# A change to a kernel

A Trainium2 kernel in Tile for eight cores. Each change is traced through the code before it is run; then its result is given, and at the end why.

## The kernel

This version passes the check below. Parts that the changes do not touch are left out, as marked.

~~~python
import numpy as np
import ml_dtypes
from contextlib import ExitStack
import concourse.bass as bass
import concourse.tile as tile
from concourse import mybir
F32 = mybir.dt.float32
BF = mybir.dt.bfloat16
ALU = mybir.AluOpType
AF = mybir.ActivationFunctionType
AX = mybir.AxisListType
P = 128
def input_shard_spec():
    return {"L0_attn_x": (("core_a", "core_b", "hbm"), None, None)}
def _const_bf():
    i = np.arange(P)
    maskq = np.where(i[None, :] > i[:, None], -30000.0, 0.0)
    same = (i[:, None] // 32) == (i[None, :] // 32)
# ... lines 19 to 23 left out
    perm = np.zeros((P, 2, 2, P))
# ... lines 25 to 50 left out
def kernel(tc, ins, outs):
    nc = tc.nc
    V, S, G, T, SY = nc.vector, nc.scalar, nc.gpsimd, nc.tensor, nc.sync
# ... lines 54 to 57 left out
    cb_d = nc.inline_tensor(cb_np, name="cbf")
# ... lines 59 to 62 left out
    with tc.tile_pool(name="sb", bufs=1) as sb, tc.tile_pool(name="wk", bufs=2) as wk, es:
        made = {}
        def st(shape, dt, name):
            if name not in made:
                made[name] = sb.tile(shape, dt, name=name)
            return made[name]
# ... lines 69 to 73 left out
        def phase(**tags):
            close_phase()
            ph_["n"] += 1
            ph_["stack"] = ExitStack()
            ph_["ps"] = ph_["stack"].enter_context(
                tc.tile_pool(name=f"ps{ph_['n']}", bufs=1, space=bass.MemoryType.PSUM, reuse_waits="tile"))
            ph_["tags"] = tags
        def bank(name, tag="b", dt=F32):
            return ph_["ps"].tile([P, 512 if dt == F32 else 1024], dt, name=name, tag=tag, bufs=ph_["tags"][tag])
        es.enter_context(tc.manual_schedule(engines={ET.Activation, ET.PE, ET.DVE}))
        es.callback(close_phase)
        phase(b=8)
# ... lines 86 to 99 left out
        f0_gate = st([P, 8], BF, "f0_gate")
# ... lines 101 to 106 left out
        rows = st([1, 128 + 8], BF, "rows")
        SY.dma_start(out=rows[:, 0:128], in_=ins["L0_ffn_shared_b"][:].unsqueeze(0))
        SY.dma_start(out=rows[:, 128:136], in_=ins["L1_ffn_gate_b"][:].unsqueeze(0))
        W1, W2, B2 = [], [], []
# ... lines 111 to 115 left out
        lw = st([P, 5, P], BF, "lw")
        nw = st([P, 1], BF, "nw")
# ... lines 118 to 130 left out
        SY.dma_start(out=nw[:], in_=ins["L1_attn_norm_w"][:].unsqueeze(1))
        f1_gate = st([P, 8], BF, "f1_gate")
        SY.dma_start(out=f1_gate[:], in_=ins["L1_ffn_gate_w"][:, :])
# ... lines 134 to 140 left out
        G.memset(onesb[:], 1.0)
        ones = onesb[0:1, :]
        identt = st([P, P], BF, "identt")
        G.affine_select(out=identt[:], in_=onesb[:], pattern=[[-1, P]], compare_op=ALU.is_equal, fill=0.0,
                        base=0, channel_multiplier=1)
        ident = identt[:]
        keep = st([P, P], BF, "keep")
# ... lines 148 to 153 left out
        S.preload_act_table_set("natural_log_exp_and_others")
        def stats_a(x, i, name):
            mv = st([P, 2, 2], F32, name + "mv")
            b6 = wk.tile([P, 6], F32, name=f"{name}b6{i}", tag="b6", bufs=4)
            V.bn_stats(out=b6[:], in_=x[:, i, :])
            V.bn_aggr(out=mv[:, i, :], in_=b6[:])
            return mv
        def rsqrt(mv, i, name, scale=1.0, bias=None):
            rs = st([P, 2], F32, name + "rs")
            ln_ = wk.tile([P, 1], F32, name=f"{name}ln{i}", tag="ln_", bufs=4)
            S.activation(out=ln_[:], in_=mv[:, i, 1:2], func=AF.Ln, scale=scale, bias=eps5 if bias is None else bias)
            S.activation(out=rs[:, i:i + 1], in_=ln_[:], func=AF.Exp, scale=-0.5)
            return rs
        def warm(n, tag="b"):
            ph_["w"] = ph_.get("w", 0) + 1
            d = bank(f"warm{ph_['w']}", tag)
            for _ in range(n):
                T.matmul(d[:], lhsT=ident, rhs=W1[0][:, 0, :], start=True, stop=True, skip_group_check=True)
        def transposes(name, srcs, tag="b"):
            pt = bank(name, tag, BF)
            for k, s_ in enumerate(srcs):
                T.transpose(out=pt[:, k * P:(k + 1) * P], in_=s_, identity=ident)
            return pt
        qb = st([P, 2, 16, 32], BF, "qb")
        kb = st([P, 2, 4, 32], BF, "kb")
        wc = st([96, 352], BF, "wc")
        vau = st([P, 2, 4, 9], BF, "vau")
        V.memset(wc[:], 0.0)
        V.memset(qb[:], 0.0)
        G.memset(kb[:], 0.0)
        G.memset(kb[:, :, :, 24:25], 1.0)
# ... lines 185 to 190 stand in the diff
        S.copy(out=xT[:], in_=pxt[:, 0:256])
        pw = bank("pw")
        T.matmul(pw[:, 0:96], lhsT=ident, rhs=wa[:], start=True, stop=False)
        T.matmul(pw[:, 0:96], lhsT=negj[:], rhs=wa[:], start=False, stop=True)
        wah = st([P, 96], BF, "wah")
        wal = st([P, 96], BF, "wal")
# ... lines 197 to 201 left out
        G.tensor_copy(out=qd, in_=q4)
        G.tensor_copy(out=wc[64:96, 128:160].rearrange("p (g d) -> p g d", g=4), in_=k4[:, :, :, 0])
        G.tensor_copy(out=wc[64:96, 320:352].rearrange("p (g d) -> p g d", g=4), in_=k4[:, :, :, 1])
        V.tensor_copy(out=wah[:], in_=pw[:, 0:96])
        V.tensor_copy(out=qsd[:, :, :, 0::2], in_=q4[:, :, :, 1::2])
        V.tensor_tensor(out=wal[:], in0=pw[:, 0:96], in1=wah[:], op=ALU.subtract)
        V.tensor_copy(out=qsd[:, :, :, 1::2], in_=q4[:, :, :, 0::2])
        V.tensor_copy(out=ksd[:, :, 0::2], in_=k4[:, :, 1::2, 0])
        V.tensor_copy(out=ksd[:, :, 1::2], in_=k4[:, :, 0::2, 0])
        pqa = bank("pqa")
# ... lines 212 to 217 left out
        V.tensor_copy(out=qah[:], in_=pqa[0:96, 0:256])
        V.tensor_tensor(out=qal[:], in0=pqa[0:96, 0:256], in1=qah[:], op=ALU.subtract)
# ... lines 220 to 223 left out
        for i in range(2):
            V.tensor_scalar(out=cst[:, i, :], in0=cf[:, 16 * i:16 * i + 16], scalar1=rs0[:, i:i + 1], scalar2=None, op0=ALU.mult)
        for i in range(2):
            pq = bank(f"pq{i}")
            pqs.append(pq)
            T.matmul(pq[:, 0:352], lhsT=qah[:, i * P:(i + 1) * P], rhs=wc[:], start=True, stop=False)
            T.matmul(pq[:, 0:352], lhsT=qal[:, i * P:(i + 1) * P], rhs=wc[:], start=False, stop=True)
        def rope_mul(i):
            V.tensor_tensor(
                out=rot[:, i].rearrange("p c (h d) -> p c h d", d=8),
                in0=pqs[i][:, 0:320].rearrange("p (c h d) -> p c h d", c=2, d=8),
                in1=cst[:, i, :].rearrange("p (c d) -> p c d", c=2).unsqueeze(2).to_broadcast([P, 2, 20, 8]),
                op=ALU.mult)
        def rope_add(i):
            V.tensor_tensor(out=rr[:, i], in0=rot[:, i, 0, :], in1=rot[:, i, 1, :], op=ALU.add)
            rq = rr[:, i, 0:128].rearrange("p (h d) -> p h d", d=8)
            rk = rr[:, i, 128:160].rearrange("p (h d) -> p h d", d=8)
            S.copy(out=kb[:, i, :, 0:16].rearrange("p h (c d) -> p h c d", c=2),
                   in_=rk.unsqueeze(2).to_broadcast([P, 4, 2, 8]))
            S.copy(out=qb[:, i, :, 0:24].rearrange("p h (c d) -> p h c d", c=3)[:, :, 0::2, :],
                   in_=rq.unsqueeze(2).to_broadcast([P, 16, 2, 8]))
            S.activation(out=vau[:, i, :, 0:8], in_=pqs[i][:, 320:352].rearrange("p (g d) -> p g d", g=4),
                         func=AF.Copy, scale=rs0[:, i:i + 1])
            return rq, rk
        def low_terms(i, rq, rk):
            V.tensor_tensor(out=kb[:, i, :, 16:24], in0=rk, in1=kb[:, i, :, 0:8], op=ALU.subtract)
            V.tensor_tensor(out=qb[:, i, :, 8:16], in0=rq, in1=qb[:, i, :, 0:8], op=ALU.subtract)
# ... lines 251 to 258 left out
        def q_transpose(name, with_k):
            pts = [bank(f"{name}{jj}", "b", BF) for jj in range(2)]
            pkt = bank(name + "k", "b", BF) if with_k else None
            for i in range(2):
                if with_k:
                    T.transpose(out=pkt[:, i * P:(i + 1) * P], in_=kb[:, i].rearrange("p g c -> p (g c)"), identity=ident)
                for j in range(4):
                    T.transpose(out=pts[j // 2][:, (j % 2) * 256 + i * P:(j % 2) * 256 + (i + 1) * P],
                                in_=qb[:, i, 4 * j:4 * j + 4, :].rearrange("p g c -> p (g c)"), identity=ident)
            if with_k:
                V.tensor_copy(out=kT[:], in_=pkt[:, 0:256])
            for jj in range(2):
                (S.copy if jj else V.tensor_copy)(
                    out=qT[:, 2 * jj:2 * jj + 2], in_=pts[jj][:, 0:512].rearrange("p (j t) -> p j t", j=2))
        q_transpose("qTp", True)
        xp = st([P, 2, P], F32, "xp")
        for i in range(2):
            G.tensor_tensor(out=xp[:, i, :], in0=x0[:, i, :], in1=boutb[:], op=ALU.add)
        x1 = st([P, 2, P], F32, "x1")
        flag = st([1, 1], mybir.dt.int32, "flag")
        def attn0(check):
            phase(po=2, s=6)
            pos = [bank(f"po{i}", "po") for i in range(2)]
            o_ps = [po[:, 0:144].rearrange("p (h d) -> p h d", d=9) for po in pos]
            units = [(p, g) for p in range(3) for g in range(4)]
            pTs, masks = {}, {}
            def scores(u):
                p, g = u
                s2 = bank(f"s{p}{g}", "s")
                r = slice(32 * g, 32 * g + 32)
# ... lines 289 to 293 left out
                pT = pTs[u] = wk.tile([P, 512], BF, name=f"pT{p}{g}", tag="pT", bufs=12)
                S.activation(out=pT[:], in_=s2[:], func=AF.Exp, scale=float(8 ** -0.5))
                if p < 2:
                    v_ = pT[:].rearrange("p (j i t) -> p j i t", j=2, i=2)[:, :, 0, :]
                else:
                    v_ = pT[:].rearrange("p (j t) -> p j t", j=4)
                masks[u] = (v_, 2 if p < 2 else 4)
            def mask(u):
                v_, n = masks[u]
                V.tensor_tensor(out=v_, in0=v_, in1=keep[:].unsqueeze(1).to_broadcast([P, n, P]), op=ALU.mult)
            def values(u):
                p, g = u
                pT = pTs[u]
                first = u == (0, 0)
                for jj in range(2 if p < 2 else 4):
                    h = 4 * g + jj + (2 * p if p < 2 else 0)
                    if p < 2:
                        b = 2 * jj * P
                        T.matmul(o_ps[0][:, h, :], lhsT=pT[:, b:b + P], rhs=vau[:, 0, g, :],
                                 start=first and jj == 0, stop=True, skip_group_check=True)
                        T.matmul(o_ps[1][:, h, :], lhsT=pT[:, b + P:b + 256], rhs=vau[:, 0, g, :],
                                 start=first and jj == 0, stop=False, skip_group_check=True)
                    else:
# ... lines 317 to 334 stand in the diff
                px[i] = bank(f"px{i}", "s")
                T.matmul(px[i][:, 0:P], lhsT=oT[:, i, :], rhs=wout[:], start=True, stop=True)
            def residual(i):
                V.tensor_tensor(out=x1[:, i, :], in0=px[i][:, 0:P], in1=xp[:, i, :], op=ALU.add)
            U = units
            for k in range(6):
                scores(U[k])
            for k in range(0, 12, 2):
                mask(U[k])
                if k == 8:
                    finish(0)
                mask(U[k + 1])
# ... lines 347 to 349 left out
                    scores(U[k + 6])
                    scores(U[k + 7])
                if k == 8:
                    project(0)
            residual(0)
# ... lines 355 to 362 stand in the diff
            ok = st([P, 2, 32], F32, "ok")
            rs_ = rsum[:].rearrange("p i h -> p (i h)")
            V.tensor_scalar(out=ok[:, 0], in0=rs_, scalar1=1e-30, scalar2=None, op0=ALU.is_gt)
# ... lines 366 to 374 stand in the diff
            maskb = c_("maskq").unsqueeze(1).to_broadcast([P, 4, P])
            for kind, (qi, ki) in enumerate([(0, 0), (1, 1), (1, 0)]):
                for g in range(4):
                    sc = bank(f"sc{kind}{g}")
                    r = slice(32 * g, 32 * g + 24)
                    o = sc[:].rearrange("p (j k) -> p j k", j=4)
                    if kind < 2:
                        T.matmul(o, lhsT=ident, rhs=maskb, start=True, stop=False, skip_group_check=True)
                    for j in range(4):
                        T.matmul(o[:, j, :], lhsT=qT[r, j, qi * P:(qi + 1) * P], rhs=kT[r, ki * P:(ki + 1) * P],
                                 start=(kind == 2), stop=True, skip_group_check=True)
                    V.tensor_reduce(out=mx[:, kind, g, :], in_=o, axis=AX.X, op=ALU.max)
            qb4 = qb[:].rearrange("p i (j g) c -> p i g j c", g=4)
            V.tensor_scalar(out=qb4[:, 0, :, :, 24], in0=mx[:, 0], scalar1=-1.0, scalar2=None, op0=ALU.mult)
            V.tensor_tensor(out=mx[:, 1], in0=mx[:, 1], in1=mx[:, 2], op=ALU.max)
# ... lines 390 to 396 stand in the diff
            hT = st([P, 256], BF, f"hT{l}")
            hlT = st([P, 256], BF, f"hlT{l}")
            rs = st([P, 2], F32, f"f{l}rs")
            def evict(dst, pt, i):
                if l == 0:
                    V.tensor_copy(out=dst[:, i * P:(i + 1) * P], in_=pt[:, 0:P])
                else:
                    V.tensor_copy(out=dst[:].rearrange("p (q m) -> p q m", q=2)[:, :, 64 * i:64 * i + 64],
                                  in_=pt[:, 0:P].rearrange("p (m q) -> p q m", q=2))
            def norm(i):
                m_, r_ = mv[:, i, 0:1], rs[:, i:i + 1]
                V.tensor_scalar(out=hh[:, i, :], in0=x[:, i, :], scalar1=m_, scalar2=r_, op0=ALU.subtract, op1=ALU.mult)
                G.tensor_scalar(out=hf[:, i, :], in0=x[:, i, :], scalar1=m_, scalar2=r_, op0=ALU.subtract, op1=ALU.mult)
                G.tensor_tensor(out=hl[:, i, :], in0=hf[:, i, :], in1=hh[:, i, :], op=ALU.subtract)
# ... lines 411 to 417 stand in the diff
                S.preload_act_table_set("gelu_and_others")
            evict(hT, transposes(f"ph{l}0", [hh[:, 0, :]], "y"), 0)
            norm(1)
# ... lines 421 to 460 stand in the diff
                py = bank(f"py{l}{e}{i}", "y")
                for c in range(4):
                    T.matmul(py[:, 0:P], lhsT=hs[c // 2][:, c % 2, i * P:(i + 1) * P], rhs=W2[l][:, e, c, :],
# ... lines 464 to 486 stand in the diff
                    pb1 = bank("pb1", "h", BF)
                    for l in range(2):
# ... lines 489 to 534 stand in the diff
            for i in range(2):
                rs = rsqrt(mv, i, "o")
            def scaled(i):
                V.scalar_tensor_tensor(out=x2[:, i], in0=acc[:, i], scalar=mv[:, i, 0:1], in1=gb[:, 0, :],
                                       op0=ALU.subtract, op1=ALU.mult)
            def added(i):
                V.scalar_tensor_tensor(out=x2[:, i], in0=x2[:, i], scalar=rs[:, i:i + 1], in1=x1b[:, i],
                                       op0=ALU.mult, op1=ALU.add)
            return x2, scaled, added
# ... lines 544 to 556 stand in the diff
            mv = stats_a(x2, 0, "c")
            added(1)
            stats_a(x2, 1, "c")
            for i in range(2):
                rx = rsqrt(mv, i, "cx", 1.0 + 1e-6, eps11)
            for i in range(2):
                rz = rsqrt(mv, i, "c")
            pts = []
# ... lines 565 to 576 stand in the diff
            va2 = st([P, 2, 16, 9], BF, "va2")
# ... lines 578 to 584 stand in the diff
                exs.append(ex)
# ... lines 586 to 614 stand in the diff
                    if n < 4:
                        m = 32 * (n + 1)
                        T.matmul(o, lhsT=pqk[0:m, 0, 128:256], rhs=vflat[0][0:m], start=True, stop=True)
                    else:
# ... lines 619 to 666 stand in the diff
                                   scalar=float(128 ** -0.5), in1=cf[:, 32:50].rearrange("p (i n) -> p i n", i=2)[:, :, 0:8],
                                   op0=ALU.mult, op1=ALU.add)
            lm = st([P, 2], F32, "lm")
# ... lines 670 to 684 stand in the diff
                G.tensor_tensor(out=xg[:, i], in0=z[:, i], in1=x2[:, i], op=ALU.add)
            gT = st([8, 256], BF, "gT")
            ao = st([P, 2, P], BF, "ao")
            aoT = st([P, 2, P], BF, "aoT")
# ... lines 689 to 722 stand in the diff
                             rhs=gT[:, i * P:(i + 1) * P], start=True, stop=True)
                S.copy(out=pgs[:, a:b, :].rearrange("p n t -> p (n t)"), in_=pG[:, 0:(b - a) * P])
                return i, a, b
# ... lines 726 to 776 stand in the diff
        rv = nc.values_load(flag[0:1, 0:1], min_val=0, max_val=P)
        with tc.If(rv < P):
            row_max()
            ffn1(*attn1(*ffn0(*attn0(False), False)))
            close_phase()
        every = st([P, 8, 256], BF, "every")
        with tc.collective(replica_groups=[list(range(8))], shared_outs=[every[:]], sems=1) as cc:
            (recv,) = cc.sems
            inc = cc.remote_dma_broadcast_einops(every[:], mine[:].rearrange("p i d -> p (i d)"), remote_sem=recv,
                                                 repeat="R p f -> S p R f")
            cc.wait_inc(recv, inc, acquire=[every[:]])
        SY.dma_start(out=out.rearrange("b (p q) d -> p b (q d)", q=2), in_=every[:])
~~~

## The check

Each version is built for the chip and then run in the instruction-level simulator with its race detector on. The run must end, and the outputs must be finite and agree with the reference within bounds. A version can fail by a data race, a semaphore race, a deadlock, NaN or inf, wrong values, a read of memory that it has not written, or a refusal by the build. The simulator fills memory that was never written with NaN and refuses most reads of bytes that still belong to an earlier tile. Tile gives a tile its slot at its first write; tiles of one tag take their slots in the order in which the code first writes them, while other ready work may be reordered; a deadlock over slots is found when the kernel is built. The race detector takes semaphore waits and drains, with what follows from them, as order. Queue order serves between TensorE's matmuls and transposes, except in the row-tile case below; on another engine it does not order a compute instruction's write after an earlier compute instruction's read, whatever the distance. It also counts as data races, when nothing orders them, two engines on one PSUM bank and 32-partition quadrant, reads included; two matmuls from different row tiles of one tiling mode into one bank and quadrant; and two Pool instructions in which different Q7 cores both read or both write the same 16 partitions, the cores being counted from each operand's start partition. A wait on an engine's compute instruction covers its earlier compute instructions. Most reads of SBUF or PSUM bytes last written under another tensor's name are refused, padding included.

## Change 1, to the kernel above

~~~diff
--- before.py
+++ after.py
@@ -185,6 +185,9 @@
         G.memset(vau[:], 1.0)
         G.affine_select(out=keep[:], in_=onesb[:], pattern=[[1, P]], compare_op=ALU.is_ge, fill=0.0,
                         base=0, channel_multiplier=-1)
+        keep64 = st([P, 64], BF, "keep64")
+        for h in range(2):
+            G.tensor_copy(out=keep64[64 * h:64 * h + 64, :], in_=keep[64 * h:64 * h + 64, 64 * h:64 * h + 64])
         pxt = transposes("pxt", [x0[:, 0, :], x0[:, 1, :]])
         xT = st([P, 256], BF, "xT")
         mv0 = [stats_a(x0, i, "a") for i in range(2)][0]
@@ -317,18 +320,14 @@
                         T.matmul(o_ps[1][:, h, :], lhsT=pT[:, jj * P:(jj + 1) * P], rhs=vau[:, 1, g, :],
                                  start=False, stop=True, skip_group_check=True)
             rsum = st([P, 2, 16], F32, "rsum")
-            rec = st([P, 2, 16], F32, "rec")
             ob = st([P, 2, P], BF, "ob")
             oT = st([P, 2, P], BF, "oT")
             px = [None, None]
             mv = [None]
             def finish(i):
-                V.reciprocal(out=rec[:, i, :], in_=o_ps[i][:, :, 8])
+                V.tensor_copy(out=rsum[:, i, :], in_=o_ps[i][:, :, 8])
                 V.tensor_tensor(out=ob[:, i, :].rearrange("p (h d) -> p h d", d=8), in0=o_ps[i][:, :, 0:8],
-                                in1=rec[:, i, :].unsqueeze(2).to_broadcast([P, 16, 8]), op=ALU.mult)
-            def save_sum(i):
-                if check:
-                    V.tensor_copy(out=rsum[:, i, :], in_=o_ps[i][:, :, 8])
+                                in1=rsum[:, i, :].unsqueeze(2).to_broadcast([P, 16, 8]), op=ALU.divide)
             def project(i):
                 pt = transposes(f"pot{i}", [ob[:, i, :]], "s")
                 (V.tensor_copy if i else S.copy)(out=oT[:, i, :], in_=pt[:, 0:P])
@@ -355,8 +354,6 @@
             mv = stats_a(x1, 0, "f0")
             finish(1)
             project(1)
-            save_sum(0)
-            save_sum(1)
             return mv, residual
         def sums_ok():
             rsum = made["rsum"]
@@ -366,9 +363,11 @@
             V.scalar_tensor_tensor(out=ok[:, 1], in0=rs_, scalar=1e30, in1=ok[:, 0], op0=ALU.is_lt, op1=ALU.mult)
             okb = st([P, 1], BF, "okb")
             V.tensor_reduce(out=okb[:], in_=ok[:, 1], axis=AX.X, op=ALU.min)
-            pf = bank("pfl", "y")
+            return okb
+        def count_ok(okb):
+            pf = bank("pfl", "m")
             T.matmul(pf[0:1, 0:1], lhsT=okb[:], rhs=onesb[:, 0:1], start=True, stop=True)
-            V.tensor_copy(out=flag[:], in_=pf[0:1, 0:1])
+            return pf
         def row_max():
             phase(b=8)
             mx = st([P, 3, 4, 4], F32, "mx")
@@ -390,7 +389,7 @@
             V.tensor_scalar(out=qb4[:, 1, :, :, 24], in0=mx[:, 1], scalar1=-1.0, scalar2=None, op0=ALU.mult)
             q_transpose("qTm", False)
         b1T = st([P, 2, 32], F32, "b1T")
-        def ffn_front(l, x, gate_w, mv, residual, fill):
+        def ffn_front(l, x, gate_w, mv, residual, fill, after_gate):
             hh = st([P, 2, P], BF, f"hh{l}")
             hl = st([P, 2, P], BF, f"hl{l}")
             hf = st([P, 2, P], F32, f"hf{l}")
@@ -411,7 +410,7 @@
             rsqrt(mv, 0, f"f{l}")
             norm(0)
             residual(1)
-            phase(y=2, h=6)
+            phase(y=2, h=5, m=1)
             stats_a(x, 1, f"f{l}")
             rsqrt(mv, 1, f"f{l}")
             if l == 0:
@@ -421,40 +420,47 @@
             fill()
             evict(hT, transposes(f"ph{l}1", [hh[:, 1, :]], "y"), 1)
             early = [ffn_w1(l, hT, 0)]
-            early.append(ffn_w1(l, hT, 1))
             for i in range(2):
                 evict(hlT, transposes(f"pl{l}{i}", [hl[:, i, :]], "y"), i)
-            pg = bank(f"pg{l}", "y")
-            lg = pg[:, 0:16].rearrange("p (i e) -> p i e", i=2)
-            for i in range(2):
-                c = slice(i * P, (i + 1) * P)
-                T.matmul(lg[:, i], lhsT=hT[:, c], rhs=gate_w[:], start=True, stop=False)
-                if l == 1:
-                    T.matmul(lg[:, i], lhsT=ones, rhs=rows[:, 128:136], start=False, stop=False)
-                T.matmul(lg[:, i], lhsT=hlT[:, c], rhs=gate_w[:], start=False, stop=True)
             top = st([P, 2, 8], F32, f"top{l}")
             lgs = st([P, 2, 8], F32, f"lgs{l}")
-            V.tensor_copy(out=lgs[:], in_=lg)
-            for i in range(2):
-                V.max(out=top[:, i, :], in_=lgs[:, i])
+            def gate():
+                pg = bank(f"pg{l}", "m")
+                lg = pg[:, 0:16].rearrange("p (i e) -> p i e", i=2)
+                for i in range(2):
+                    c = slice(i * P, (i + 1) * P)
+                    T.matmul(lg[:, i], lhsT=hT[:, c], rhs=gate_w[:], start=True, stop=False)
+                    if l == 1:
+                        T.matmul(lg[:, i], lhsT=ones, rhs=rows[:, 128:136], start=False, stop=False)
+                    T.matmul(lg[:, i], lhsT=hlT[:, c], rhs=gate_w[:], start=False, stop=True)
+                V.tensor_copy(out=lgs[:], in_=lg)
+                for i in range(2):
+                    V.max(out=top[:, i, :], in_=lgs[:, i])
+                after_gate(lgs, top)
+            early.append(ffn_w1(l, hT, 1, gate))
             return hT, lgs, top, early
-        def ffn_w1(l, hT, e):
-            hs = []
-            for a in range(2):
-                hE = wk.tile([P, 2, 256], BF, name=f"hE{l}{e}{a}", tag="hE", bufs=8)
-                pH = bank(f"pH{l}{e}{a}", "h")
+        def ffn_w1(l, hT, e, mid=None):
+            hs = [wk.tile([P, 2, 256], BF, name=f"hE{l}{e}{a}", tag="hE", bufs=8) for a in range(2)]
+            pHs = [None, None]
+            def mm(a):
+                pHs[a] = bank(f"pH{l}{e}{a}", "h")
                 for k in range(2):
                     c = 2 * a + k
-                    T.matmul(pH[:, k * 256:(k + 1) * 256], lhsT=W1[l][:, e, c * P:(c + 1) * P], rhs=hT[:], start=True, stop=True)
+                    T.matmul(pHs[a][:, k * 256:(k + 1) * 256], lhsT=W1[l][:, e, c * P:(c + 1) * P], rhs=hT[:], start=True, stop=True)
+            def act(a):
                 for k in range(2):
                     b = b1T[:, l, 4 * e + 2 * a + k:4 * e + 2 * a + k + 1]
-                    if l == 0 or a == 0 or e % 2 == 0:
-                        S.activation(out=hE[:, k, :], in_=pH[:, k * 256:(k + 1) * 256],
-                                     func=AF.Gelu if l == 0 else AF.Relu, bias=b)
+                    o = pHs[a][:, k * 256:(k + 1) * 256]
+                    if l == 0 or a == 0 or e < 3:
+                        S.activation(out=hs[a][:, k, :], in_=o, func=AF.Gelu if l == 0 else AF.Relu, bias=b)
                     else:
-                        V.tensor_scalar(out=hE[:, k, :], in0=pH[:, k * 256:(k + 1) * 256], scalar1=b, scalar2=0.0,
-                                        op0=ALU.add, op1=ALU.max)
-                hs.append(hE)
+                        V.tensor_scalar(out=hs[a][:, k, :], in0=o, scalar1=b, scalar2=0.0, op0=ALU.add, op1=ALU.max)
+            mm(0)
+            mm(1)
+            act(0)
+            if mid is not None:
+                mid()
+            act(1)
             return hs
         def ffn_w2(l, e, hs, comb, acc, dst):
             for i in range(2):
@@ -464,23 +470,32 @@
                              start=(c == 0), stop=(c == 3))
                 V.scalar_tensor_tensor(out=dst[:, i, :], in0=py[:, 0:P], scalar=comb[:, i, e:e + 1],
                                        in1=acc[:, i, :], op0=ALU.mult, op1=ALU.add)
-        def ffn_experts(l, hT, early, comb, acc, dst, hooks):
+        def ffn_experts(l, hT, early, comb, first, acc, dst, hooks):
             hs = list(early)
             for e in range(8):
-                ffn_w2(l, e, hs[e], comb, acc, dst if e == 7 else acc)
+                ffn_w2(l, e, hs[e], comb, first if e == 0 else acc, dst if e == 7 else acc)
                 if len(hs) < 8:
                     hs.append(ffn_w1(l, hT, len(hs)))
-                if e in hooks:
-                    hooks[e]()
-        def comb_T(l, comb):
+                for h in hooks.get(e, ()):
+                    h()
+        def b2_hooks(l, comb, acc):
             cbf = st([P, 2, 8], BF, f"cbf{l}")
-            V.tensor_copy(out=cbf[:], in_=comb[:])
-            pt = bank(f"pct{l}", "y", BF)
-            for i in range(2):
-                T.transpose(out=pt[0:8, i * P:(i + 1) * P], in_=cbf[:, i, :], identity=ident)
             cT = st([8, 256], BF, f"cT{l}")
-            V.tensor_copy(out=cT[:], in_=pt[0:8, 0:256])
-            return cT
+            t = {}
+            def a():
+                V.tensor_copy(out=cbf[:], in_=comb[:])
+            def b():
+                t["p"] = bank(f"pct{l}", "m", BF)
+                for i in range(2):
+                    T.transpose(out=t["p"][0:8, i * P:(i + 1) * P], in_=cbf[:, i, :], identity=ident)
+            def c():
+                V.tensor_copy(out=cT[:], in_=t["p"][0:8, 0:256])
+                t["b"] = bank(f"pb{l}", "m")
+                for i in range(2):
+                    T.matmul(t["b"][:, i * P:(i + 1) * P], lhsT=cT[:, i * P:(i + 1) * P], rhs=B2[l][:], start=True, stop=True)
+            def d():
+                V.tensor_tensor(out=acc[:], in0=acc[:], in1=t["b"][:, 0:256].rearrange("p (i d) -> p i d", i=2), op=ALU.add)
+            return {0: [a], 1: [b], 2: [c], 3: [d]}
         def ffn0(mv, residual, first):
             def fill():
                 if first:
@@ -489,46 +504,55 @@
                         T.transpose(out=pb1[:, l * 32:(l + 1) * 32], in_=b1s[:, l, :], identity=ident[0:32, 0:32])
                     S.copy(out=b1T[:].rearrange("p l c -> p (l c)"), in_=pb1[:, 0:64])
                 warm(3, "h")
-            hT, lg, top, early = ffn_front(0, x1, f0_gate, mv, residual, fill)
             dl = st([P, 2], F32, "dl")
             th = st([P, 2], F32, "th")
             w2m = st([P, 2], F32, "w2m")
             comb = st([P, 2, 8], F32, "comb0")
             m1 = st([P, 2, 8], F32, "m1")
             m2 = st([P, 2, 8], F32, "m2")
-            V.tensor_tensor(out=dl[:], in0=top[:, :, 0], in1=top[:, :, 1], op=ALU.subtract)
-            S.activation(out=th[:], in_=dl[:], func=AF.Tanh, scale=0.5)
-            psh = bank("psh", "y")
+            def after_gate(lg, top):
+                V.tensor_tensor(out=dl[:], in0=top[:, :, 0], in1=top[:, :, 1], op=ALU.subtract)
+                S.activation(out=th[:], in_=dl[:], func=AF.Tanh, scale=0.5)
+                for i in range(2):
+                    V.tensor_scalar(out=m2[:, i], in0=lg[:, i], scalar1=top[:, i, 1:2], scalar2=None, op0=ALU.is_ge)
+                V.tensor_scalar(out=w2m[:], in0=th[:], scalar1=-0.5, scalar2=0.5, op0=ALU.mult, op1=ALU.add)
+                for i in range(2):
+                    V.tensor_scalar(out=m1[:, i], in0=lg[:, i], scalar1=top[:, i, 0:1], scalar2=th[:, i:i + 1],
+                                    op0=ALU.is_ge, op1=ALU.mult)
+                for i in range(2):
+                    V.scalar_tensor_tensor(out=comb[:, i], in0=m1[:, i], scalar=w2m[:, i:i + 1], in1=m2[:, i],
+                                           op0=ALU.add, op1=ALU.mult)
+            hT, lg, top, early = ffn_front(0, x1, f0_gate, mv, residual, fill, after_gate)
+            psh = bank("psh", "m")
             for i in range(2):
                 T.matmul(psh[:, i * P:(i + 1) * P], lhsT=hT[:, i * P:(i + 1) * P], rhs=f0_sw[:], start=True, stop=False)
                 T.matmul(psh[:, i * P:(i + 1) * P], lhsT=ones, rhs=rows[:, 0:128], start=False, stop=True)
             sh = st([P, 2, P], F32, "sh")
+            shh = st([P, 2, P], F32, "shh")
             S.activation(out=sh[:].rearrange("p i d -> p (i d)"), in_=psh[:, 0:256], func=AF.Gelu)
+            V.tensor_scalar(out=shh[:], in0=sh[:], scalar1=0.5, scalar2=None, op0=ALU.mult)
             early.append(ffn_w1(0, hT, 2))
-            for i in range(2):
-                V.tensor_scalar(out=m2[:, i], in0=lg[:, i], scalar1=top[:, i, 1:2], scalar2=None, op0=ALU.is_ge)
-            V.tensor_scalar(out=w2m[:], in0=th[:], scalar1=-0.5, scalar2=0.5, op0=ALU.mult, op1=ALU.add)
-            for i in range(2):
-                V.tensor_scalar(out=m1[:, i], in0=lg[:, i], scalar1=top[:, i, 0:1], scalar2=th[:, i:i + 1],
-                                op0=ALU.is_ge, op1=ALU.mult)
-            for i in range(2):
-                V.scalar_tensor_tensor(out=comb[:, i], in0=m1[:, i], scalar=w2m[:, i:i + 1], in1=m2[:, i],
-                                       op0=ALU.add, op1=ALU.mult)
-            cT = comb_T(0, comb)
-            pb = bank("pb0", "y")
-            for i in range(2):
-                T.matmul(pb[:, i * P:(i + 1) * P], lhsT=cT[:, i * P:(i + 1) * P], rhs=B2[0][:], start=True, stop=True)
             acc = st([P, 2, P], F32, "acc0")
-            V.scalar_tensor_tensor(out=acc[:], in0=sh[:], scalar=0.5, in1=pb[:, 0:256].rearrange("p (i d) -> p i d", i=2),
-                                   op0=ALU.mult, op1=ALU.add)
             x1b = st([P, 2, P], F32, "x1b")
             for i in range(2):
                 G.tensor_tensor(out=x1b[:, i], in0=x1[:, i], in1=gb[:, 1, :], op=ALU.add)
-            def lw_transposes():
-                plw = transposes("plw", [lw[:, k, :] for k in range(5)], "y")
-                V.tensor_copy(out=lwT[:].rearrange("p k d -> p (k d)"), in_=plw[:, 0:640])
-                V.tensor_copy(out=nwf[:], in_=nw[:])
-            ffn_experts(0, hT, early, comb, acc, acc, {2: sums_ok, 3: lw_transposes} if first else {})
+            hooks = b2_hooks(0, comb, acc)
+            if first:
+                t = {}
+                def sums():
+                    t["ok"] = sums_ok()
+                def count():
+                    t["pf"] = count_ok(t["ok"])
+                def store():
+                    V.tensor_copy(out=flag[:], in_=t["pf"][0:1, 0:1])
+                def lw_t():
+                    t["lw"] = transposes("plw", [lw[:, k, :] for k in range(5)], "m")
+                def lw_out():
+                    V.tensor_copy(out=lwT[:].rearrange("p k d -> p (k d)"), in_=t["lw"][:, 0:640])
+                    V.tensor_copy(out=nwf[:], in_=nw[:])
+                for k, f in [(0, sums), (3, count), (4, store), (4, lw_t), (5, lw_out)]:
+                    hooks.setdefault(k, []).append(f)
+            ffn_experts(0, hT, early, comb, shh, acc, acc, hooks)
             S.preload_act_table_set("natural_log_exp_and_others")
             x2 = st([P, 2, P], F32, "x2")
             mv = [stats_a(acc, i, "o") for i in range(2)][0]
@@ -544,13 +568,12 @@
         lwT = st([P, 5, P], BF, "lwT")
         nwf = st([P, 1], F32, "nwf")
         def attn1(x2, scaled, added):
-            phase(b=8)
+            phase(a=4, b=3, l=1)
             z = st([P, 2, P], F32, "z")
             zb = st([P, 2, P], BF, "zb")
             xn = st([P, 2, P], BF, "xn")
             zT = st([P, 2, P], BF, "zT")
             xnT = st([P, 2, P], BF, "xnT")
-            mr = st([P, 2], F32, "mr")
             scaled(0)
             added(0)
             scaled(1)
@@ -565,12 +588,12 @@
             for i in range(2):
                 V.tensor_scalar(out=xn[:, i], in0=x2[:, i], scalar1=mv[:, i, 0:1], scalar2=rx[:, i:i + 1],
                                 op0=ALU.subtract, op1=ALU.mult)
-                pts.append(transposes(f"pxn{i}", [xn[:, i]]))
-            V.scalar_tensor_tensor(out=mr[:], in0=mv[:, :, 0], scalar=-1.0, in1=rz[:], op0=ALU.mult, op1=ALU.mult)
+                pts.append(transposes(f"pxn{i}", [xn[:, i]], "a"))
             for i in range(2):
                 V.tensor_scalar(out=xnT[:, i], in0=pts[i][:, 0:P], scalar1=nwf[:, 0:1], scalar2=None, op0=ALU.mult)
             for i in range(2):
-                S.activation(out=zb[:, i], in_=x2[:, i], func=AF.Identity, scale=rz[:, i:i + 1], bias=mr[:, i:i + 1])
+                V.tensor_scalar(out=zb[:, i], in0=x2[:, i], scalar1=mv[:, i, 0:1], scalar2=rz[:, i:i + 1],
+                                op0=ALU.subtract, op1=ALU.mult)
                 G.tensor_scalar(out=z[:, i], in0=x2[:, i], scalar1=mv[:, i, 0:1], scalar2=rz[:, i:i + 1],
                                 op0=ALU.subtract, op1=ALU.mult)
             pqk = st([P, 2, 256], BF, "pqk")
@@ -578,7 +601,7 @@
             G.memset(va2[:], 1.0)
             pps, exs = [], []
             for i in range(2):
-                pp = bank(f"pp{i}")
+                pp = bank(f"pp{i}", "a")
                 pps.append(pp)
                 T.matmul(pp[:, 0:384], lhsT=xnT[:, i], rhs=lwT[:, 0:3].rearrange("p k d -> p (k d)"), start=True, stop=True)
                 ex = wk.tile([P, 256], F32, name=f"ex{i}", tag="ex")
@@ -586,29 +609,33 @@
                 S.activation(out=ex[:], in_=pp[:, 0:256], func=AF.Exp)
             for i in range(2):
                 S.copy(out=va2[:, i, :, 0:8], in_=pps[i][:, 256:384].rearrange("p (h d) -> p h d", d=8))
-            pzt = transposes("pzt", [zb[:, 0], zb[:, 1]])
-            pm = bank("pm")
+            pzt = transposes("pzt", [zb[:, 0], zb[:, 1]], "b")
+            pm = bank("pm", "l")
             for i in range(2):
                 T.matmul(pm[:, 4 * i:4 * i + 4], lhsT=zb[:, i], rhs=c_("seg"), start=True, stop=True)
                 T.matmul(pm[:, 128 + i * P:128 + (i + 1) * P], lhsT=c_("cum"), rhs=zb[:, i], start=True, stop=True)
+            S.copy(out=zT[:].rearrange("p i t -> p (i t)"), in_=pzt[:, 0:256])
+            mst = st([P, 8], BF, "mst")
             for i in range(2):
                 V.tensor_scalar(out=exs[i][:], in0=exs[i][:], scalar1=1.0, scalar2=None, op0=ALU.min)
                 V.scalar_tensor_tensor(out=pqk[:, i], in0=pps[i][:, 0:256], scalar=0.0, in1=exs[i][:], op0=ALU.max, op1=ALU.add)
-            mst = st([P, 8], BF, "mst")
-            V.tensor_copy(out=mst[:], in_=pm[:, 0:8])
+                if i == 0:
+                    V.tensor_copy(out=mst[:], in_=pm[:, 0:8])
             qTf = st([P, 2, P], BF, "qTf")
             kTf = st([P, 2, P], BF, "kTf")
             qm = st([P, 2, 4, P], BF, "qm")
             hmv = c_("hm").rearrange("p (j t) -> p j t", j=4)
             vflat = [va2[:, i].rearrange("p h d -> p (h d)") for i in range(2)]
+            sbr = st([P, 7, 144], BF, "sbr")
             sbk = st([P, 7, 144], BF, "sbk")
             def qk_transposes(i):
-                pt = transposes(f"pqt{i}", [pqk[:, i, 0:P], pqk[:, i, P:256]])
-                V.tensor_tensor(out=qm[:, i], in0=pt[:, 0:P].unsqueeze(1).to_broadcast([P, 4, P]), in1=hmv, op=ALU.mult)
-                S.copy(out=kTf[:, i], in_=pt[:, P:256])
-                S.copy(out=qTf[:, i], in_=pt[:, 0:P])
+                ptq = transposes(f"ptq{i}", [pqk[:, i, 0:P]], "b")
+                ptk = transposes(f"ptk{i}", [pqk[:, i, P:256]], "b")
+                V.tensor_tensor(out=qm[:, i], in0=ptq[:, 0:P].unsqueeze(1).to_broadcast([P, 4, P]), in1=hmv, op=ALU.mult)
+                S.copy(out=kTf[:, i], in_=ptk[:, 0:P])
+                S.copy(out=qTf[:, i], in_=ptq[:, 0:P])
             def states(q):
-                pst = bank(f"pst{q}")
+                pst = bank(f"pst{q}", "b")
                 nn = 3 if q < 2 else 1
                 for n in range(3 * q, 3 * q + nn):
                     o = pst[:, (n % 3) * 144:(n % 3) * 144 + 144]
@@ -619,48 +646,52 @@
                         m = 32 * (n - 3)
                         T.matmul(o, lhsT=pqk[:, 0, 128:256], rhs=vflat[0], start=True, stop=False)
                         T.matmul(o, lhsT=pqk[0:m, 1, 128:256], rhs=vflat[1][0:m], start=False, stop=True)
-                return pst
-            def states_out(q, pst):
+                S.copy(out=sbr[:, 3 * q:3 * q + nn, :].rearrange("p n c -> p (n c)"), in_=pst[:, 0:nn * 144])
+            def states_out(q):
                 nn = 3 if q < 2 else 1
-                V.tensor_tensor(out=sbk[:, 3 * q:3 * q + nn, :],
-                                in0=pst[:, 0:nn * 144].rearrange("p (n c) -> p n c", n=nn),
+                V.tensor_tensor(out=sbk[:, 3 * q:3 * q + nn, :], in0=sbr[:, 3 * q:3 * q + nn, :],
                                 in1=c_("blk").unsqueeze(1).to_broadcast([P, nn, 144]), op=ALU.mult)
+            aT = [[wk.tile([P, 2, 4, 64], BF, name=f"aT{i}{b}", tag="aT", bufs=4) for b in range(2)] for i in range(2)]
+            pas = {}
+            def lin_scores(i):
+                for b in range(2):
+                    pas[i, b] = bank(f"pa{i}{b}", "a")
+                for h in range(2):
+                    t = slice(64 * h, 64 * h + 64)
+                    for g in (0, 2, 1, 3):
+                        r = slice(32 * g, 32 * g + 32)
+                        T.matmul(pas[i, g // 2][t, (g % 2) * 256:(g % 2) * 256 + 256].rearrange("p (j t) -> p j t", j=4),
+                                 lhsT=kTf[r, i, t], rhs=qm[r, i, :, t], start=True, stop=True,
+                                 skip_group_check=True)
+            def lin_mask(i, b, direct):
+                k64 = keep64[:].unsqueeze(1).to_broadcast([P, 8, 64])
+                dst = aT[i][b][:].rearrange("p g j t -> p (g j) t")
+                src = pas[i, b][:].rearrange("p (x t) -> p x t", t=64)
+                if not direct:
+                    S.copy(out=dst, in_=src)
+                    src = dst
+                V.tensor_tensor(out=dst, in0=src, in1=k64, op=ALU.mult)
             qk_transposes(0)
-            ps0 = states(0)
-            S.copy(out=zT[:].rearrange("p i t -> p (i t)"), in_=pzt[:, 0:256])
+            states(0)
+            pu = bank("pu", "l")
             qk_transposes(1)
-            aT = [[wk.tile([P, 4, P], BF, name=f"aT{i}{g}", tag="aT", bufs=8) for g in range(4)] for i in range(2)]
-            keepb = keep[:].unsqueeze(1).to_broadcast([P, 4, P])
-            def lin_scores(i):
-                for g in range(4):
-                    pa = bank(f"pa{i}{g}")
-                    r = slice(32 * g, 32 * g + 32)
-                    T.matmul(pa[:], lhsT=kTf[r, i, :], rhs=qm[r, i].rearrange("p j t -> p (j t)"), start=True, stop=True)
-                    dst = aT[i][g]
-                    pv = pa[:].rearrange("p (j t) -> p j t", j=4)
-                    if g % 2:
-                        S.copy(out=dst[:], in_=pv)
-                        G.affine_select(out=dst[:], in_=dst[:], pattern=[[0, 4], [1, P]], compare_op=ALU.is_ge,
-                                        fill=0.0, base=0, channel_multiplier=-1)
-                    else:
-                        V.tensor_tensor(out=dst[:], in0=pv, in1=keepb, op=ALU.mult)
             lin_scores(0)
-            pu = bank("pu")
             for i in range(2):
                 T.matmul(pu[:, i * P:(i + 1) * P], lhsT=zT[:, i], rhs=lwT[:, 4], start=True, stop=True)
             T.matmul(pu[:, 256:264], lhsT=lw[:, 4, :], rhs=mst[:], start=True, stop=True)
+            lin_scores(1)
             wst = st([P, 8], BF, "wst")
+            ub = st([P, 2, P], F32, "ub")
             V.tensor_copy(out=wst[:], in_=pu[:, 256:264])
-            ub = st([P, 2, P], F32, "ub")
             S.copy(out=ub[:].rearrange("p i d -> p (i d)"), in_=pu[:, 0:256])
-            states_out(0, ps0)
-            ps1 = states(1)
+            states(1)
+            lin_mask(0, 0, True)
             L = st([P, 2, 9], F32, "L")
             scr = st([P, 2, P], F32, "scr")
-            pl = bank("plg")
+            pl = bank("plg", "b")
             for i in range(2):
                 T.matmul(pl[:, 8 * i:8 * i + 8], lhsT=zT[:, i], rhs=wst[:], start=True, stop=True)
-                V.tensor_tensor_reduce(out=scr[:, i], in0=pm[:, 128 + i * P:128 + (i + 1) * P], in1=ub[:, i],
+                V.tensor_tensor_reduce(out=scr[:, i], in0=ub[:, i], in1=pm[:, 128 + i * P:128 + (i + 1) * P],
                                        scale=cf[:, 50 + i:51 + i], scalar=0.0, op0=ALU.mult, op1=ALU.add,
                                        accum_out=L[:, i, 8:9])
             V.scalar_tensor_tensor(out=L[:, :, 0:8], in0=pl[:, 0:16].rearrange("p (i n) -> p i n", i=2),
@@ -670,15 +701,16 @@
             V.tensor_reduce(out=lm[:], in_=L[:], axis=AX.X, op=ALU.max)
             V.tensor_tensor(out=L[:], in0=L[:], in1=lm[:].unsqueeze(2).to_broadcast([P, 2, 9]), op=ALU.subtract)
             S.activation(out=L[:], in_=L[:], func=AF.Exp)
-            states_out(1, ps1)
-            ps2 = states(2)
-            lin_scores(1)
+            lin_mask(0, 1, False)
+            states(2)
+            states_out(0)
             V.tensor_reduce(out=lm[:], in_=L[:], axis=AX.X, op=ALU.add)
-            V.reciprocal(out=lm[:], in_=lm[:])
+            rec = st([P, 2], F32, "rec")
+            V.reciprocal(out=rec[:], in_=lm[:])
             gbf = st([P, 2, 8], BF, "gbf")
-            V.tensor_tensor(out=gbf[:], in0=L[:, :, 0:8], in1=lm[:].unsqueeze(2).to_broadcast([P, 2, 8]), op=ALU.mult)
+            V.tensor_tensor(out=gbf[:], in0=L[:, :, 0:8], in1=rec[:].unsqueeze(2).to_broadcast([P, 2, 8]), op=ALU.mult)
             gcur = st([P, 2], F32, "gcur")
-            V.tensor_tensor(out=gcur[:], in0=L[:, :, 8], in1=lm[:], op=ALU.mult)
+            V.tensor_tensor(out=gcur[:], in0=L[:, :, 8], in1=rec[:], op=ALU.mult)
             xg = st([P, 2, P], F32, "xg")
             for i in range(2):
                 G.tensor_scalar(out=z[:, i], in0=z[:, i], scalar1=gcur[:, i:i + 1], scalar2=None, op0=ALU.mult)
@@ -689,34 +721,39 @@
             den = st([P, 2, 16], F32, "den")
             pn = [None, None]
             def lin_values(i):
-                pn[i] = bank(f"pn{i}")
+                pn[i] = bank(f"pn{i}", "b")
                 num = pn[i][:, 0:144]
-                if i == 1:
-                    T.matmul(num, lhsT=qTf[:, 1, :], rhs=sbk[:, 3, :], start=True, stop=False, skip_group_check=True)
-                for g in (0, 2, 1, 3):
-                    for j in range(4):
-                        h = 4 * g + j
-                        T.matmul(num[:, 9 * h:9 * h + 9], lhsT=aT[i][g][:, j, :], rhs=va2[:, i, h, :], start=(i == 0),
-                                 stop=True, skip_group_check=True)
+                for h in range(2):
+                    t = slice(64 * h, 64 * h + 64)
+                    inter = 2 * (2 * i + h) - 1
+                    if inter > 0:
+                        T.matmul(num[t, :], lhsT=qTf[:, i, t], rhs=sbk[:, inter, :], start=True, stop=False,
+                                 skip_group_check=True)
+                    for g in range(4):
+                        for j in range(4):
+                            c = 4 * g + j
+                            T.matmul(num[t, 9 * c:9 * c + 9], lhsT=aT[i][g // 2][t, g % 2, j, :], rhs=va2[t, i, c, :],
+                                     start=(inter < 0), stop=True, skip_group_check=True)
             def lin_out(i):
                 nv = pn[i][:, 0:144].rearrange("p (h d) -> p h d", d=9)
                 V.tensor_scalar(out=den[:, i], in0=nv[:, :, 8], scalar1=1e-6, scalar2=None, op0=ALU.add)
-                V.reciprocal(out=den[:, i], in_=den[:, i])
-                V.tensor_scalar(out=den[:, i], in0=den[:, i], scalar1=gcur[:, i:i + 1], scalar2=None, op0=ALU.mult)
                 V.tensor_tensor(out=ao[:, i].rearrange("p (h d) -> p h d", d=8), in0=nv[:, :, 0:8],
-                                in1=den[:, i].unsqueeze(2).to_broadcast([P, 16, 8]), op=ALU.mult)
-                pt = transposes(f"pat{i}", [ao[:, i]])
+                                in1=den[:, i].unsqueeze(2).to_broadcast([P, 16, 8]), op=ALU.divide)
+            def ao_out(i):
+                pt = transposes(f"pat{i}", [ao[:, i]], "b")
                 S.copy(out=aoT[:, i], in_=pt[:, 0:P])
             pgt = bank("pgt", "b", BF)
             for i in range(2):
                 T.transpose(out=pgt[0:8, i * P:(i + 1) * P], in_=gbf[:, i, :], identity=ident)
+            lin_mask(1, 0, True)
             V.tensor_copy(out=gT[:], in_=pgt[0:8, 0:256])
+            lin_mask(1, 1, False)
             lin_values(0)
             pgs = st([P, 10, P], BF, "pgs")
             pg_sb = st([P, 10, P], BF, "pg_sb")
             order = [(0, n) for n in range(3)] + [(1, n) for n in range(7)]
             def gate_rows(i, a, b):
-                pG = bank(f"pG{a}")
+                pG = bank(f"pG{a}", "a")
                 for k in range(a, b):
                     n = order[k][1]
                     T.matmul(pG[:, (k - a) * P:(k - a + 1) * P], lhsT=sel[:, n * P:(n + 1) * P],
@@ -726,51 +763,62 @@
             def gated(i, a, b):
                 V.tensor_tensor(out=pg_sb[:, a:b, :], in0=pgs[:, a:b, :],
                                 in1=qTf[:, i].unsqueeze(1).to_broadcast([P, b - a, P]), op=ALU.mult)
+            states_out(1)
             r0_ = gate_rows(0, 0, 3)
-            lin_out(0)
-            states_out(2, ps2)
-            gated(*r0_)
             r1_ = gate_rows(1, 3, 7)
             r2_ = gate_rows(1, 7, 10)
             lin_values(1)
+            states_out(2)
+            lin_out(0)
+            gated(*r0_)
             gated(*r1_)
+            lin_out(1)
             gated(*r2_)
+            ao_out(0)
             x3 = st([P, 2, P], F32, "x3")
-            pxo = [bank(f"pxo{i}") for i in range(2)]
+            t3 = st([P, 2, P], F32, "t3")
+            pxo = [bank(f"pxo{i}", "a") for i in range(2)]
             def project(i, a, b):
+                o = pxo[i][:, 0:P]
                 for k in range(a, b):
                     n = order[k][1]
-                    T.matmul(pxo[i][:, 0:P], lhsT=pg_sb[:, k, :],
-                             rhs=sbk[:, n, :].rearrange("p (h d) -> p h d", d=9)[:, :, 0:8], start=(k == a), stop=False)
-                T.matmul(pxo[i][:, 0:P], lhsT=aoT[:, i], rhs=lwT[:, 3], start=False, stop=True)
+                    T.matmul(o, lhsT=pg_sb[:, k, :],
+                             rhs=sbk[:, n, :].rearrange("p (h d) -> p h d", d=9)[:, :, 0:8], start=(k == a), stop=(k == b - 1))
+            def attend(i):
+                T.matmul(pxo[i][:, P:256], lhsT=aoT[:, i], rhs=lwT[:, 3], start=True, stop=True)
             def residual(i):
-                V.tensor_tensor(out=x3[:, i], in0=pxo[i][:, 0:P], in1=xg[:, i], op=ALU.add)
+                V.tensor_tensor(out=t3[:, i], in0=pxo[i][:, 0:P], in1=xg[:, i], op=ALU.add)
+                V.scalar_tensor_tensor(out=x3[:, i], in0=pxo[i][:, P:256], scalar=gcur[:, i:i + 1], in1=t3[:, i],
+                                       op0=ALU.mult, op1=ALU.add)
             project(0, 0, 3)
-            lin_out(1)
+            attend(0)
+            ao_out(1)
             residual(0)
             mv3 = stats_a(x3, 0, "f1")
             project(1, 3, 10)
+            attend(1)
             return x3, mv3, residual
         mine = st([P, 2, P], BF, "mine")
         def ffn1(x3, mv, residual):
             x3b = st([P, 2, P], BF, "x3b")
             acc = st([P, 2, P], F32, "acc1")
-            hT, lg, top, early = ffn_front(1, x3, f1_gate, mv, residual, lambda: warm(3, "h"))
-            G.tensor_copy(out=x3b[:], in_=x3[:])
+            x3p = st([P, 2, P], F32, "x3p")
             mask = st([P, 2, 8], F32, "mask1")
-            for i in range(2):
-                V.tensor_scalar(out=mask[:, i], in0=lg[:, i], scalar1=top[:, i, 1:2], scalar2=None, op0=ALU.is_ge)
+            def after_gate(lg, top):
+                for i in range(2):
+                    V.tensor_scalar(out=mask[:, i], in0=lg[:, i], scalar1=top[:, i, 1:2], scalar2=None, op0=ALU.is_ge)
+            def fill():
+                G.tensor_copy(out=x3b[:], in_=x3[:])
+                warm(3, "h")
+            hT, lg, top, early = ffn_front(1, x3, f1_gate, mv, residual, fill, after_gate)
             perm = c_("perm").rearrange("p (a q m) -> p a q m", a=2, q=2)
+            pb = bank("pperm", "m")
+            for q in range(2):
+                for a in range(2):
+                    T.matmul(pb[:, q * P:(q + 1) * P], lhsT=perm[:, a, q, :], rhs=x3b[:, a, :], start=(a == 0), stop=(a == 1))
+            V.tensor_copy(out=x3p[:], in_=pb[:, 0:256].rearrange("p (i d) -> p i d", i=2))
             early.append(ffn_w1(1, hT, 2))
-            cT = comb_T(1, mask)
-            pb = bank("pb1", "y")
-            for q in range(2):
-                o = pb[:, q * P:(q + 1) * P]
-                for a in range(2):
-                    T.matmul(o, lhsT=perm[:, a, q, :], rhs=x3b[:, a, :], start=(a == 0), stop=False)
-                T.matmul(o, lhsT=cT[:, q * P:(q + 1) * P], rhs=B2[1][:], start=False, stop=True)
-            V.tensor_copy(out=acc[:], in_=pb[:, 0:256].rearrange("p (i d) -> p i d", i=2))
-            ffn_experts(1, hT, early, mask, acc, mine, {})
+            ffn_experts(1, hT, early, mask, x3p, acc, mine, b2_hooks(1, mask, acc))
         mvr = attn0(True)
         ffn1(*attn1(*ffn0(*mvr, True)))
         close_phase()
~~~

### Trace

1. Hunks in order.
- `keep64`: new SBUF [P,64] BF, two Pool copies out of `keep`.
- attn0: `rec` dropped, `rsum` now holds the sums, divide replaces reciprocal and multiply; `save_sum` removed.
- `sums_ok` split; `pfl` moves to tag `m`.
- ffn phase becomes `y=2, h=5, m=1`; gate and `ffn_w1` reordered; `after_gate` callbacks added.
- `ffn_experts` takes `first` and hook lists; `b2_hooks` uses `cbf`, `cT` and tag `m`.
- ffn0: `shh` seeds the accumulation; hooks at 0 to 5.
- attn1: phase `a=4, b=3, l=1`; `mr` dropped, `sbr`, `rec`, `t3` added; `aT` becomes 64 by 64 blocks; `pm` and `pu` take tag `l`.
- ffn1: `x3p` from `pperm`, bias through hooks.

2. `keep64`. The `affine_select` on `keep` precedes both copies. h=0 reads rows 0-63, columns 0-63; h=1 rows 64-127, columns 64-127. Each is an upper-triangular block in local indices, so the two halves carry the same mask. All 128 rows are written under the name `keep64`.

3. attn0. `V.tensor_copy(out=rsum[:, i, :], in_=o_ps[i][:, :, 8])` precedes the divide, whose in0 is PSUM and in1 SBUF: only one PSUM tensor input, which the Trainium skill's PSUM page requires. `rsum` is F32, and `rsum[:, i, :]` is broadcast to [P,16,8]. Both halves are written by `finish(0)` and `finish(1)` before `sums_ok`. The name `rec` is later made as [P,2] in attn1; attn0 no longer makes it, so `made` holds only one shape.

4. Tag `m`, one slot, ffn0 with hooks: `pg0`, `psh`, `pct0`, `pb0`, `pfl`, `plw`. `pg0` is last read by `V.tensor_copy(out=lgs[:], in_=lg)`; `psh` by the Gelu activation. Hook 1 writes `pct0`; hook 2 reads it into `cT`, then writes `pb0`; hook 3 runs `d`, which reads `pb0`, then `count` writes `pfl`; hook 4 runs `store`, then `lw_t`; hook 5 reads `plw`. Every last reader stands ahead of the next first write and depends on nothing from the next tile. No cycle here. In ffn1: `pg1`, `pperm`, `pct1`, `pb1`-named bias bank, same pattern.

5. Accumulation. e=0 writes `acc` from `shh` (or `x3p`); e=1 to 3 read `acc`; hook 3 adds the bias in place; e=7 writes `dst`. `acc` is written before any read. In `ffn_w1` the tag `hE` has eight slots and at most three early experts hold six. `h=5`: the two `pH` banks of an expert are read by its own `act` calls. These close.

6. attn1, tag `a`, four slots: `pxn0`, `pxn1`, `pp0`, `pp1`, then `pa00`, `pa01`, `pa10`, `pa11`, then `pG0`, `pG3`, `pG7`, `pxo0`, `pxo1`. `pa10` takes `pp0`'s slot; its readers `ex`, `va2`, `pqk` are all emitted before `lin_scores(1)`. `pG0` follows `lin_mask(0, 0, True)`; `pxo0` follows `lin_mask(1, 1, False)`. No cycle.

7. Tag `b`, three slots: `pzt`, `ptq0`, `ptk0`, `pst0`, `ptq1`, `ptk1`, `pst1`, `plg`, `pst2`, `pgt`, `pn0`, `pn1`, `pat0`, `pat1`. `pst0` replaces `pzt`, read by the `zT` copy beforehand. `plg` replaces `ptq1`, read by `qm` and `qTf`. `pn0` replaces `plg`, read into `L`. `pat1` replaces `pn0`, read by `lin_out(0)`. No cycle.

8. Tag `l`, one slot: `pm = bank("pm", "l")`, then `pu = bank("pu", "l")`. Writers of `pm`: the `seg` matmuls into columns 0-7 and the `cum` matmuls into 128-383. Readers: `V.tensor_copy(out=mst[:], in_=pm[:, 0:8])`, early, and `V.tensor_tensor_reduce(out=scr[:, i], in0=ub[:, i], in1=pm[:, 128 + i * P:128 + (i + 1) * P], ...)`, late. Question: does the late reader stand before `pu`'s first write?
It does not. `pu` is first written by `T.matmul(pu[:, i * P:(i + 1) * P], lhsT=zT[:, i], ...)`, after `lin_scores(0)`. Next comes `S.copy(out=ub[:]..., in_=pu[:, 0:256])`, and only afterwards the reduce reads `ub` with `pm`.
With `phase(a=4, b=3, l=1)`, `bank` passes `bufs=1`, so `pu` must take `pm`'s slot. The chain is: first `pu` matmul waits for the release of `pm`; that release waits for both reduces; each reduce needs `ub`; `ub` needs the `pu` matmuls. This closes on itself.
Could the slot be given sooner? A tile is released after all its accessors, and `pm` has an accessor that consumes data from `pu`. Emission order in the code cannot remove it: `scr` needs both operands. PE also follows the manual schedule, so no reordering helps. Under `phase(b=8)` in the old code the two tiles had separate slots of one eight-deep tag.

9. `lin_scores` row tiles. For h=0, g=0 and g=1 both write `pas[i, 0]`, partitions 0-63, with K=32 from rows 0-31 and 32-63; g=2 and g=3 do the same in `pas[i, 1]`. The order `(0, 2, 1, 3)` puts one matmul between, but no wait. The Trainium skill's PSUM page says different row tiles may not access one bank at once and that software must order them; queue order does not serve there. This is a bank conflict, met only if the kernel reaches the simulator.

10. For the `aT` matmuls h=0 uses rows 0-63 into partitions 0-63; h=1 rows 64-127 into 64-127, so their row tiles fall in different quadrants. `inter` is -1, 1, 3, 5, and state n covers the first 32(n+1) tokens: 64, 128, 192, the prefixes needed. The i=0, h=0 group uses `start=True` per head on columns written once; clearing bits leaves the data. `states_out(0)` and `states_out(1)` precede the reads of 1, 3 and 5.

11. Remaining attn1. `attend` starts its own group in columns 128-255 of `pxo[i]` after `project` has finished, so its cleared bits cost nothing. `residual` reads one PSUM operand in each instruction. `rec` is written before `gbf` and `gcur`.

12. Weighing. Step 8 is a cycle over one PSUM slot, present on every schedule and in the straight path, and slot deadlocks are found at build. Step 9 would be a race in simulation, which the build precedes. The forecast is a deadlock over the slot of tag `l`, between `pm` and `pu`.

Verdict before the run: it deadlocks (chance of passing: 2 in 100).

### Result

The version deadlocked.

~~~text
concourse.bass_interp.DeadlockException: Deadlock detected!
Tile pu_829 (needed by I-847, InstMatmult from kernel.py::680) is waiting for a slot of tag 'l' of pool 'ps4' (bufs=1); all of that tag's slots are held by pm_796.
If the tiles on a line above must be live at the same time, raise bufs= for their tag or give some of them another tag.
Core 0, ins I-848, InstMatmult from kernel.py::680 deadlocked waiting for instruction I-847, InstMatmult from kernel.py::680 to start in instruction I-848
Core 0, ins I-849, InstMatmult from kernel.py::681 deadlocked waiting for instruction I-848, InstMatmult from kernel.py::680 to start in instruction I-849
Core 0, ins I-849, InstMatmult from kernel.py::681 deadlocked waiting for instruction I-847, InstMatmult from kernel.py::680 to start in instruction I-849
Core 0, ins I-852, InstMatmult from kernel.py::663 deadlocked waiting for instruction I-849, InstMatmult from kernel.py::681 to start in instruction I-852
Core 0, ins I-853, InstMatmult from kernel.py::663 deadlocked waiting for instruction I-852, InstMatmult from kernel.py::663 to start in instruction I-853
Core 0, ins I-854, InstMatmult from kernel.py::663 deadlocked waiting for instruction I-852, InstMatmult from kernel.py::663 to start in instruction I-854
Core 0, ins I-855, InstMatmult from kernel.py::663 deadlocked waiting for instruction I-853, InstMatmult from kernels/tile_own_1
~~~

## Trying a fix

Step 8 found it: `pu_829`, needed by I-847, wants tag `l` (`bufs=1`), held by `pm_796`. `pu` can leave tag `l`; `b` recycles soon enough, while `a` would block on `pa` banks. Step 9's row-tile conflict needs one bank per `g`. The message is cut.

~~~diff
--- before.py
+++ after.py
@@ -652,20 +652,18 @@
                 V.tensor_tensor(out=sbk[:, 3 * q:3 * q + nn, :], in0=sbr[:, 3 * q:3 * q + nn, :],
                                 in1=c_("blk").unsqueeze(1).to_broadcast([P, nn, 144]), op=ALU.mult)
-            aT = [[wk.tile([P, 2, 4, 64], BF, name=f"aT{i}{b}", tag="aT", bufs=4) for b in range(2)] for i in range(2)]
-            pas = {}
+            aT = [wk.tile([P, 2, 4, 64], BF, name=f"aT{g}", tag="aT", bufs=4) for g in range(4)]
+            pas = [bank(f"pa{g}", "a") for g in range(4)]
             def lin_scores(i):
-                for b in range(2):
-                    pas[i, b] = bank(f"pa{i}{b}", "a")
                 for h in range(2):
                     t = slice(64 * h, 64 * h + 64)
                     for g in (0, 2, 1, 3):
                         r = slice(32 * g, 32 * g + 32)
-                        T.matmul(pas[i, g // 2][t, (g % 2) * 256:(g % 2) * 256 + 256].rearrange("p (j t) -> p j t", j=4),
+                        T.matmul(pas[g][t, i * 256:i * 256 + 256].rearrange("p (j t) -> p j t", j=4),
                                  lhsT=kTf[r, i, t], rhs=qm[r, i, :, t], start=True, stop=True,
                                  skip_group_check=True)
-            def lin_mask(i, b, direct):
+            def lin_mask(g, direct):
                 k64 = keep64[:].unsqueeze(1).to_broadcast([P, 8, 64])
-                dst = aT[i][b][:].rearrange("p g j t -> p (g j) t")
-                src = pas[i, b][:].rearrange("p (x t) -> p x t", t=64)
+                dst = aT[g][:].rearrange("p i j t -> p (i j) t")
+                src = pas[g][:].rearrange("p (x t) -> p x t", t=64)
                 if not direct:
                     S.copy(out=dst, in_=src)
@@ -674,5 +672,5 @@
             qk_transposes(0)
             states(0)
-            pu = bank("pu", "l")
+            pu = bank("pu", "b")
             qk_transposes(1)
             lin_scores(0)
@@ -686,5 +684,5 @@
             S.copy(out=ub[:].rearrange("p i d -> p (i d)"), in_=pu[:, 0:256])
             states(1)
-            lin_mask(0, 0, True)
+            lin_mask(0, True)
             L = st([P, 2, 9], F32, "L")
             scr = st([P, 2, P], F32, "scr")
@@ -702,5 +700,5 @@
             V.tensor_tensor(out=L[:], in0=L[:], in1=lm[:].unsqueeze(2).to_broadcast([P, 2, 9]), op=ALU.subtract)
             S.activation(out=L[:], in_=L[:], func=AF.Exp)
-            lin_mask(0, 1, False)
+            lin_mask(1, False)
             states(2)
             states_out(0)
@@ -733,5 +731,5 @@
                         for j in range(4):
                             c = 4 * g + j
-                            T.matmul(num[t, 9 * c:9 * c + 9], lhsT=aT[i][g // 2][t, g % 2, j, :], rhs=va2[t, i, c, :],
+                            T.matmul(num[t, 9 * c:9 * c + 9], lhsT=aT[g][t, i, j, :], rhs=va2[t, i, c, :],
                                      start=(inter < 0), stop=True, skip_group_check=True)
             def lin_out(i):
@@ -746,7 +744,7 @@
             for i in range(2):
                 T.transpose(out=pgt[0:8, i * P:(i + 1) * P], in_=gbf[:, i, :], identity=ident)
-            lin_mask(1, 0, True)
+            lin_mask(2, True)
             V.tensor_copy(out=gT[:], in_=pgt[0:8, 0:256])
-            lin_mask(1, 1, False)
+            lin_mask(3, False)
             lin_values(0)
             pgs = st([P, 10, P], BF, "pgs")
~~~

`pst0` is copied out before `pu`, and `wst` and `ub` read `pu` before `pst1`, so three `b` slots suffice; `pm` stays alone in `l`. Each score bank now serves one row group, with `i` choosing the columns; all four masks already precede `lin_values(0)`, so four `a` slots still suffice and PSUM still totals eight banks. Risks are a race or a wrong value elsewhere that the deadlock hid, such as the Pool copies into `keep64` or the 64-row matmuls. Chance of passing: 70 in 100.

The patched version stopped with an error in the simulator.

~~~text
concourse.bass_interp.WorkerFailure: Worker process crashed during simulation: 1 (exit code 1), 2 (exit code 1), 3 (exit code 1), 4 (exit code 1), 5 (exit code 1), 6 (exit code 1), 7 (exit code 1), 8 (exit code 1)
Worker 1 raised NotImplementedError: DVE TensorTensor wait:S[DVE_88]>=39 out=[dt.bfloat16@ob_285_set:[[256, 128], [1, 128]]] in=[dt.float32@po0_282_set:[[512, 128], [9, 16], [1, 8]], dt.float32@rsum_284_set:[[32, 128], [1, 16], [0, 8]]] op=AluOpType.divide  update:S[DVE_88]++1 layer=timed_kernel: divide has no VectorE implementation on trn2 (neuron-cc rejects it); use GpSimd
(The other workers' errors are in this exception's `raised`, and on stderr.)
~~~

### A second try, on top of the first

The slot deadlock is gone: the version builds and simulates until worker 1 stops in `finish`. A fault that the deadlock hid now shows. The message names a DVE TensorTensor with output `ob_285_set`, inputs `po0_282_set` and `rsum_284_set`, and `AluOpType.divide`, which has no VectorE implementation on trn2. Change 1 set this off by replacing reciprocal and multiply with one divide. `lin_out` makes the same slip with `den`. GpSimd, which the message suggests, cannot take the numerator, because `o_ps` and `pn` lie in PSUM, as the Trainium skill's PSUM page states. A repair must therefore restore `V.reciprocal` and `ALU.mult` at both places. In attn0 the reciprocal gets its own tile here: `sums_ok` still reads the sums in `rsum`, and the name `rec` now belongs to a [P, 2] tile in `made`. `den` has no later reader, so it can be inverted in place.

~~~diff
--- before.py
+++ after.py
@@ -321,4 +321,5 @@
                                  start=False, stop=True, skip_group_check=True)
             rsum = st([P, 2, 16], F32, "rsum")
+            rinv = st([P, 2, 16], F32, "rinv")
             ob = st([P, 2, P], BF, "ob")
             oT = st([P, 2, P], BF, "oT")
@@ -327,6 +328,7 @@
             def finish(i):
                 V.tensor_copy(out=rsum[:, i, :], in_=o_ps[i][:, :, 8])
+                V.reciprocal(out=rinv[:, i, :], in_=rsum[:, i, :])
                 V.tensor_tensor(out=ob[:, i, :].rearrange("p (h d) -> p h d", d=8), in0=o_ps[i][:, :, 0:8],
-                                in1=rsum[:, i, :].unsqueeze(2).to_broadcast([P, 16, 8]), op=ALU.divide)
+                                in1=rinv[:, i, :].unsqueeze(2).to_broadcast([P, 16, 8]), op=ALU.mult)
             def project(i):
                 pt = transposes(f"pot{i}", [ob[:, i, :]], "s")
@@ -736,6 +738,7 @@
                 nv = pn[i][:, 0:144].rearrange("p (h d) -> p h d", d=9)
                 V.tensor_scalar(out=den[:, i], in0=nv[:, :, 8], scalar1=1e-6, scalar2=None, op0=ALU.add)
+                V.reciprocal(out=den[:, i], in_=den[:, i])
                 V.tensor_tensor(out=ao[:, i].rearrange("p (h d) -> p h d", d=8), in0=nv[:, :, 0:8],
-                                in1=den[:, i].unsqueeze(2).to_broadcast([P, 16, 8]), op=ALU.divide)
+                                in1=den[:, i].unsqueeze(2).to_broadcast([P, 16, 8]), op=ALU.mult)
             def ao_out(i):
                 pt = transposes(f"pat{i}", [ao[:, i]], "b")
~~~

Both divides become operations that the kernel before the change already ran on VectorE, with the same shapes and one PSUM input. `rsum` keeps the raw sums for `sums_ok`, and `attend` with `gcur` still applies the gate once. The new tile `rinv` takes 128 bytes per partition, the size of the dropped `rec`. The run stopped early, so the new attn1 layout and its 64-row matmuls are still untested; that is the main risk. Chance of passing: 77 in 100.

The patched version passed the check.

The patched version passed in the simulator and was not run on a chip. It cures the `pm` and `pu` deadlock and removes the unsupported divides. Given up are the single divides and an overlap: every mask now waits for both `lin_scores` calls. "must therefore restore" is too strong: it is the repair tried here, not shown to be the only one. The first try's "needs one bank per `g`" is too strong as well: a wait between the matmuls of the two row groups would also keep them apart. The conflict of step 9 never ran, so its new bank layout is not proven as a repair.

## Why change 1 failed

Two tiles that must be live together cannot share one slot. The rule comes from the message and the code: the reduce needs `pm` and data derived from `pu` at once. In the earlier kernel `phase(b=8)` gave both tiles room.

The second fault has its own rule, which the simulator's message states: VectorE has no divide on trn2. It is about the operation, not about where the operands lie. Before the change `finish` and `lin_out` used `V.reciprocal` and `ALU.mult`.

On a chip. The build stops while the instructions are being ordered, so no program exists and nothing reaches a chip.

The trace in hindsight. The forecast was right. Step 8 decided it and holds.

The result settles nothing of step 9, because the build stopped first. The code supports it: g=0 and g=1 both write `pas[i, 0]`, with no wait between. The patched version does not have that conflict, since `pas[g]` gives each row group its own bank.

Steps 6 and 7 recount correctly if slots go by turn (`pxo0` follows `pa11`, `plg` follows `ptq1`), but they are wrong to treat the turn as fixing the slot. In the earlier passing kernel `pm` is the sixth tile of the eight-slot tag `b` in `attn1` and `pu` the fourteenth, so a strict turn would have made `pu` wait for `pm` there too. A tile can take any slot of its tag that is free. Their finding of no cycle stands, because the readers of the earlier tiles need nothing from the later ones.

Step 3 tested the divide's operands for memory but not whether VectorE has the operation. The run of the first try showed that it does not; the deadlock had hidden this second fault.

To carry over. When a change splits one deep PSUM tag into shallow ones, find the last reader of each tile that shares a slot. If that reader also needs data computed from the next tile of the tag, the one slot closes a cycle. When a change swaps in another ALU operation, check that the engine has it, besides checking its operands.
